# A change to a kernel

A Trainium2 kernel in Tile for eight cores. Each change is traced through the code before it is run; then its result is given, and at the end why.

## The reference

~~~python
import numpy as np
import jax
import jax.numpy as jnp
def _softmax(x, axis=-1):
    return jax.nn.softmax(x, axis=axis)
def _gelu(x):
    return jax.nn.gelu(x, approximate=True)
def _silu(x):
    return jax.nn.silu(x)
def _sigmoid(x):
    return jax.nn.sigmoid(x)
def _layernorm(x, axis=-1, eps=1e-05):
    m = jnp.mean(x, axis=axis, keepdims=True)
    v = jnp.var(x, axis=axis, keepdims=True)
    return (x - m) / jnp.sqrt(v + eps)
def _scatter_add(tgt, idx, src, axis=0):
    return tgt.at[idx].add(src)
def _segment_sum(src, seg, n):
    return jax.ops.segment_sum(src, seg, n)
kernel_name = 'mk_adaln_d1_jaxref_r8_d22552'
def setup_float32(seed: int=0):
    np.random.seed(seed)
    _w = jnp.asarray
    def _L0_attn_setup():
        import jax, jax.numpy as jnp
        import numpy as np
        H = 16
        KVH = 4
        D = 128
        HID = 256
        EPS = 1e-06
        GROUPS = H // KVH
        def elu_plus_one(x):
            return jax.nn.elu(x) + 1.0
        def _repeat_kv(x, b, s):
            x = x.reshape(b, s, KVH, 1, D)
            x = jnp.broadcast_to(x, (b, s, KVH, GROUPS, D))
            return x.reshape(b, s, H * D)
        def _split_heads(x, b, s, nh):
            return x.reshape(b, s, nh, D).transpose(0, 2, 1, 3)
        key = jax.random.key(0)
        ks = jax.random.split(key, 8)
        s = 0.02
        return {'hidden_states': jax.random.normal(ks[0], (2, 512, HID), jnp.float32), 'Wq': jax.random.normal(ks[1], (H * D, HID), jnp.float32) * s, 'bq': jnp.zeros((H * D,), jnp.float32), 'Wk': jax.random.normal(ks[2], (KVH * D, HID), jnp.float32) * s, 'bk': jnp.zeros((KVH * D,), jnp.float32), 'Wv': jax.random.normal(ks[3], (KVH * D, HID), jnp.float32) * s, 'bv': jnp.zeros((KVH * D,), jnp.float32), 'Wo': jax.random.normal(ks[4], (HID, H * D), jnp.float32) * s}
    _L0_attn_in = _L0_attn_setup()
    def _L0_ffn_setup():
        import jax, jax.numpy as jnp
        import numpy as np
        TOP_K = 4
        NUM_EXPERTS = 16
        key = jax.random.key(0)
        ks = jax.random.split(key, 6)
        B, S, H, I, E = (2, 128, 256, 224, NUM_EXPERTS)
        return {'x': jax.random.normal(ks[0], (B, S, H), dtype=jnp.float32), 'router_w': jax.random.normal(ks[1], (E, H), dtype=jnp.float32) * 0.02, 'expert_bias': jnp.zeros((E,), dtype=jnp.float32), 'gate_proj': jax.random.normal(ks[2], (E, H, I), dtype=jnp.float32) * 0.02, 'up_proj': jax.random.normal(ks[3], (E, H, I), dtype=jnp.float32) * 0.02, 'down_proj': jax.random.normal(ks[4], (E, I, H), dtype=jnp.float32) * 0.02}
    _L0_ffn_in = _L0_ffn_setup()
    _L0_c = _w((lambda *s: np.random.randn(*s).astype(np.float32) * 0.05)(8, 256))
    _L0_wmod = _w((lambda *s: np.random.randn(*s).astype(np.float32) * 0.05)(256, 6 * 256) * 256 ** (-0.5))
    _d = {'L0_attn_hidden_states': _L0_attn_in['hidden_states'], 'L0_attn_Wq': _L0_attn_in['Wq'], 'L0_attn_bq': _L0_attn_in['bq'], 'L0_attn_Wk': _L0_attn_in['Wk'], 'L0_attn_bk': _L0_attn_in['bk'], 'L0_attn_Wv': _L0_attn_in['Wv'], 'L0_attn_bv': _L0_attn_in['bv'], 'L0_attn_Wo': _L0_attn_in['Wo'], 'L0_ffn_router_w': _L0_ffn_in['router_w'], 'L0_ffn_expert_bias': _L0_ffn_in['expert_bias'], 'L0_ffn_gate_proj': _L0_ffn_in['gate_proj'], 'L0_ffn_up_proj': _L0_ffn_in['up_proj'], 'L0_ffn_down_proj': _L0_ffn_in['down_proj'], 'L0_c': _L0_c, 'L0_wmod': _L0_wmod}
    _x0 = _d['L0_attn_hidden_states']
    _d['L0_attn_hidden_states'] = jax.random.normal(jax.random.fold_in(jax.random.key(0), 1), (8, 256, 256), dtype=_x0.dtype)
    del _x0
    return _d
def reference_float32(L0_attn_hidden_states, L0_attn_Wq, L0_attn_bq, L0_attn_Wk, L0_attn_bk, L0_attn_Wv, L0_attn_bv, L0_attn_Wo, L0_ffn_router_w, L0_ffn_expert_bias, L0_ffn_gate_proj, L0_ffn_up_proj, L0_ffn_down_proj, L0_c, L0_wmod):
    def _L0_attn_ref(hidden_states, Wq, bq, Wk, bk, Wv, bv, Wo):
        import jax, jax.numpy as jnp
        import numpy as np
        H = 16
        KVH = 4
        D = 128
        HID = 256
        EPS = 1e-06
        GROUPS = H // KVH
        def elu_plus_one(x):
            return jax.nn.elu(x) + 1.0
        def _repeat_kv(x, b, s):
            x = x.reshape(b, s, KVH, 1, D)
            x = jnp.broadcast_to(x, (b, s, KVH, GROUPS, D))
            return x.reshape(b, s, H * D)
        def _split_heads(x, b, s, nh):
            return x.reshape(b, s, nh, D).transpose(0, 2, 1, 3)
        b, s, _ = hidden_states.shape
        q = hidden_states @ Wq.T + bq
        k = hidden_states @ Wk.T + bk
        v = hidden_states @ Wv.T + bv
        k = _repeat_kv(k, b, s)
        v = _repeat_kv(v, b, s)
        q = _split_heads(q, b, s, H)
        k = _split_heads(k, b, s, H)
        v = _split_heads(v, b, s, H)
        sq = elu_plus_one(q)
        sk = elu_plus_one(k)
        kv = jnp.einsum('bhsd,bhse->bhde', sk, v)
        qkv = jnp.einsum('bhsd,bhde->bhse', sq, kv)
        k_sum = sk.sum(axis=2)
        norm = jnp.einsum('bhsd,bhd->bhs', sq, k_sum)
        attn = qkv / (norm[..., None] + EPS)
        attn = attn.transpose(0, 2, 1, 3).reshape(b, s, H * D)
        return attn @ Wo.T
    def _L0_ffn_ref(x, router_w, expert_bias, gate_proj, up_proj, down_proj):
        import jax, jax.numpy as jnp
        import numpy as np
        TOP_K = 4
        NUM_EXPERTS = 16
        logits = jnp.einsum('bsh,eh->bse', x, router_w) + expert_bias
        scores = jax.nn.softmax(logits, axis=-1)
        top_w, top_idx = jax.lax.top_k(scores, TOP_K)
        top_w = top_w / jnp.sum(top_w, axis=-1, keepdims=True)
        g = jnp.einsum('bsh,khe->bske', x, gate_proj)
        u = jnp.einsum('bsh,khe->bske', x, up_proj)
        act = jax.nn.silu(g) * u
        out = jnp.einsum('bske,keh->bskh', act, down_proj)
        sel = jnp.take_along_axis(out, top_idx[..., None], axis=2)
        return jnp.sum(sel * top_w[..., None], axis=2)
    x = L0_attn_hidden_states
    mod = (_silu(L0_c) @ L0_wmod).reshape(L0_c.shape[0], 6, 1, -1)
    sa, ca, ga, sb, cb, gb = (mod[:, 0], mod[:, 1], mod[:, 2], mod[:, 3], mod[:, 4], mod[:, 5])
    ga = (2 * (ga >= 0) - 1) * jnp.maximum(jnp.abs(ga), 0.25)
    gb = (2 * (gb >= 0) - 1) * jnp.maximum(jnp.abs(gb), 0.25)
    h = _layernorm(x, axis=-1) * (1 + ca) + sa
    x = x + ga * _L0_attn_ref(h, L0_attn_Wq, L0_attn_bq, L0_attn_Wk, L0_attn_bk, L0_attn_Wv, L0_attn_bv, L0_attn_Wo)
    h = _layernorm(x, axis=-1) * (1 + cb) + sb
    x = x + gb * _L0_ffn_ref(h, L0_ffn_router_w, L0_ffn_expert_bias, L0_ffn_gate_proj, L0_ffn_up_proj, L0_ffn_down_proj)
    return x
_drawn_inputs = setup_float32
def setup_float32(seed=0):
    import zlib
    import numpy as np
    out = dict(_drawn_inputs(seed))
    spreads = {'L0_attn_bq': (0.0, 2.0),
     'L0_attn_bk': (0.0, 2.0),
     'L0_attn_bv': (0.0, 0.392),
     'L0_ffn_expert_bias': (0.0, 0.8)}
    factors = {'L0_attn_Wq': 86.956,
     'L0_attn_Wk': 22.541,
     'L0_attn_Wv': 8.0,
     'L0_ffn_router_w': 8.0,
     'L0_ffn_gate_proj': 8.0,
     'L0_ffn_up_proj': 8.0,
     'L0_ffn_down_proj': 8.0,
     'L0_c': 2.676,
     'L0_wmod': 2.673}
    for name, (base, spread) in spreads.items():
        noise = np.random.default_rng([zlib.crc32(name.encode()), seed]).standard_normal(out[name].shape)
        drawn = base * np.exp(spread * noise) if base else spread * noise
        out[name] = jnp.asarray(drawn.astype(out[name].dtype))
    for name, factor in factors.items():
        out[name] = (out[name] * factor).astype(out[name].dtype)
    return out
def setup_inputs():
    return {k: jnp.asarray(v).astype(jnp.bfloat16) for k, v in setup_float32(0).items()}
def reference(**inputs):
    out = reference_float32(**{k: v.astype(jnp.float32) for k, v in inputs.items()})
    return jax.tree.map(lambda v: v.astype(jnp.bfloat16), out)
~~~

## The kernel

This version passes the check below.

~~~python
import concourse.bass as bass
import concourse.tile as tile
from concourse import mybir
from concourse.masks import make_identity
BF = mybir.dt.bfloat16
F32 = mybir.dt.float32
ALU = mybir.AluOpType
ACT = mybir.ActivationFunctionType
SH = ("core_a", "core_b", "hbm")
H, KVH, D, HID, S = 16, 4, 128, 256, 256
E, I = 16, 224
def input_shard_spec():
    return {
        "L0_attn_hidden_states": (SH, None, None),
        "L0_c": (SH, None),
    }
def kernel(tc, ins, outs):
    nc = tc.nc
    with tc.sbuf_pool(name="const", bufs=1) as cp, \
            tc.sbuf_pool(name="work", bufs=3) as wp, \
            tc.psum_pool(name="ps", bufs=2) as pp, \
            tc.manual_schedule():
        body(tc, nc, ins, outs, cp, wp, pp)
def body(tc, nc, ins, outs, cp, wp, pp):
    x_d = ins["L0_attn_hidden_states"]
    out_d = outs[0]
    def ps(tag, shape=(128, 512), dt=F32):
        return pp.tile(list(shape), dt, tag=tag, name="ps_" + tag, bufs=2)
    rot = [0]
    def nxt(shape=(128, 512), dt=F32):
        rot[0] += 1
        return ps("abr"[(rot[0] - 1) % 3], shape, dt)
    x_sb = cp.tile([128, 2, HID], BF, name="x_sb")
    nc.sync.dma_start(out=x_sb[:], in_=x_d[0].rearrange("(t p) h -> p t h", p=128))
    c_sb = cp.tile([2, 128], BF, name="c_sb")
    nc.scalar.dma_start(out=c_sb[:], in_=ins["L0_c"].rearrange("o (k p) -> (o k) p", p=128))
    wm1 = cp.tile([128, 2, 768], BF, name="wm1")
    wmod_r = ins["L0_wmod"].rearrange("(k p) m -> p k m", p=128)
    nc.sync.dma_start(out=wm1[:], in_=wmod_r[:, :, 0:768])
    fill = cp.tile([128, 512], BF, name="fill")
    nc.vector.memset(fill[:], 0.0)
    dmo = cp.tile([128, 1], F32, name="dmo")
    nc.scalar.activation(dmo[:], fill[:, 0:1], ACT.Exp)
    bias = cp.tile([128, 3072], BF, name="bias")
    nc.gpsimd.memset(bias[:, 0:1024], 0.0)
    nc.vector.memset(bias[:, 1024:3072], 0.0)
    for j, nm_ in enumerate(("L0_attn_bk", "L0_attn_bv", "L0_attn_bq")):
        w_ = (512, 512, 2048)[j]
        nc.scalar.dma_start(out=bias[0:1, 512 * j:512 * j + w_], in_=ins[nm_].rearrange("(o d) -> o d", o=1))
    wk = cp.tile([128, 2, 512], BF, name="wk")
    wv = cp.tile([128, 2, 512], BF, name="wv")
    wq = cp.tile([128, 2, 2048], BF, name="wq")
    wo = cp.tile([128, H, HID], BF, name="wo")
    wm2 = cp.tile([128, 2, 768], BF, name="wm2")
    gw = cp.tile([128, 2, E, I], BF, name="gw")
    uw = cp.tile([128, 2, E, I], BF, name="uw")
    dw = cp.tile([128, 28, HID], BF, name="dw")
    rw_r = cp.tile([16, HID], BF, name="rw_r")
    ebb = cp.tile([128, 16], BF, name="ebb")
    nc.sync.dma_start_transpose(out=wk[:], in_=ins["L0_attn_Wk"][:, :])
    nc.sync.dma_start_transpose(out=wv[:], in_=ins["L0_attn_Wv"][:, :])
    for i in range(2):
        nc.sync.dma_start_transpose(out=wq[:, :, 1024 * i:1024 * i + 1024],
                                    in_=ins["L0_attn_Wq"][1024 * i:1024 * i + 1024, :])
    for i in range(2):
        nc.sync.dma_start_transpose(out=wo[:, 8 * i:8 * i + 8, :],
                                    in_=ins["L0_attn_Wo"][:, 1024 * i:1024 * i + 1024])
    nc.sync.dma_start(out=wm2[:], in_=wmod_r[:, :, 768:1536])
    dflat = ins["L0_ffn_down_proj"].rearrange("e i h -> (e i) h").rearrange("(a m c) h -> a m c h", a=2, c=14)
    for a in range(2):
        es = slice(8 * a, 8 * a + 8)
        for w_, nm_ in ((gw, "L0_ffn_gate_proj"), (uw, "L0_ffn_up_proj")):
            src = ins[nm_].rearrange("e (p k) i -> k p e i", k=2)
            for k in range(2):
                nc.sync.dma_start(out=w_[:, k, es, :], in_=src[k, :, es, :])
        nc.sync.dma_start(out=dw[:, 14 * a:14 * a + 14, :], in_=dflat[a])
    def chunks(w_, a, k):
        v_ = w_[:, k, 8 * a:8 * a + 8, :].rearrange("p e i -> p (e i)")
        return v_.rearrange("p (m c) -> p c m", c=14)
    ident = cp.tile([128, 128], BF, name="ident")
    make_identity(nc, ident[:])
    epst = cp.tile([128, 1], F32, name="epst")
    nc.gpsimd.memset(epst[:], 1e-5)
    mhalf = cp.tile([128, 2], F32, name="mhalf")
    nc.gpsimd.memset(mhalf[:], -0.5)
    ones = cp.tile([128, 256], BF, name="ones")
    nc.gpsimd.memset(ones[:], 1.0)
    def ln_rstd(mv, n):
        rs = wp.tile([128, n], F32, name=f"rs{n}")
        ve = wp.tile([128, n], F32, name=f"ve{n}")
        nc.gpsimd.tensor_scalar(ve[:], mv, 1e-5, None, op0=ALU.add)
        nc.gpsimd.tensor_tensor(rs[:], ve[:], mhalf[:, 0:n], ALU.pow)
        return rs
    def ln_xn(src, mean, rstd):
        xn = wp.tile([128, HID], BF, name="xn")
        nc.vector.tensor_scalar(xn[:], src, mean, rstd, op0=ALU.subtract, op1=ALU.mult)
        return xn
    def ln_T(xn, strided, tp):
        for k in range(2):
            v_ = xn[:].rearrange("p (m k) -> p k m", k=2)[:, k] if strided else xn[:, 128 * k:128 * k + 128]
            nc.tensor.transpose(tp[:, k, :], v_, ident[:])
    def ln_evac(tp, hT, t, mod):
        tok = slice(128 * t, 128 * t + 128)
        nc.vector.tensor_scalar(hT[0][:, tok], tp[:, 0, :], mod[:, 2:3], mod[:, 0:1], op0=ALU.mult, op1=ALU.add)
        nc.scalar.activation(hT[1][:, tok], tp[:, 1, :], ACT.Identity, bias=mod[:, 1:2], scale=mod[:, 3:4])
    def warm(n, w=512):
        w_ = ps("acc")
        for _ in range(n):
            nc.tensor.matmul(w_[:, 0:w], fill[:, 0:128], fill[:, 0:w], start=True, stop=True)
    warm(9, 256)
    cT = ps("r", (128, 2), BF)
    nc.tensor.transpose(cT[:], c_sb[:], ident[0:2, 0:2])
    warm(5, 256)
    st = wp.tile([128, 2, 6], F32, name="st")
    mvs, rss = [], []
    cm = wp.tile([128, 2], F32, name="cm")
    for t in range(2):
        mv = wp.tile([128, 2], F32, name="mv")
        nc.vector.bn_stats(st[:, t], x_sb[:, t, :])
        if t == 0:
            nc.vector.tensor_scalar(cm[:], cT[:], -80.0, None, op0=ALU.max)
        nc.vector.bn_aggr(mv[:], st[:, t])
        mvs.append(mv)
        rss.append(ln_rstd(mv[:, 1:2], 1))
    ec = wp.tile([128, 2], F32, name="ec")
    nc.scalar.activation(ec[:], cm[:], ACT.Exp, scale=-1.0)
    ec1 = wp.tile([128, 2], F32, name="ec1")
    nc.vector.tensor_scalar(ec1[:], ec[:], 1.0, None, op0=ALU.add)
    scu = cp.tile([128, 2], F32, name="scu")
    nc.vector.tensor_copy(scu[:], cT[:])
    rc = cp.tile([128, 2], F32, name="rc")
    nc.vector.reciprocal(rc[:], ec1[:])
    scT = cp.tile([128, 2, 1], BF, name="scT")
    nc.vector.tensor_tensor(scT[:, :, 0], scu[:], rc[:], ALU.mult)
    scL = cp.tile([128, 2, 1], BF, name="scL")
    def gate_cols(x_, n):
        s_ = wp.tile([128, n], F32, name=f"gs{n}")
        nc.gpsimd.tensor_scalar(s_[:], x_[:], 0.0, 2.0, op0=ALU.is_ge, op1=ALU.mult)
        nc.gpsimd.tensor_scalar(s_[:], s_[:], -1.0, None, op0=ALU.add)
        m_ = wp.tile([128, n], F32, name=f"gm{n}")
        nc.gpsimd.tensor_tensor(m_[:], x_[:], s_[:], ALU.mult)
        nc.gpsimd.tensor_scalar(m_[:], m_[:], 0.25, None, op0=ALU.max)
        g_ = wp.tile([128, n], F32, name=f"gc{n}")
        nc.gpsimd.tensor_tensor(g_[:], m_[:], s_[:], ALU.mult)
        gh = wp.tile([128, n, 1], BF, name=f"gh{n}")
        nc.gpsimd.tensor_copy(gh[:, :, 0], g_[:])
        gl = wp.tile([128, n, 1], BF, name=f"gl{n}")
        nc.gpsimd.tensor_tensor(gl[:, :, 0], g_[:], gh[:, :, 0], ALU.subtract)
        return gh, gl
    def gate_rows(gh, gl, n, tag, name):
        gp = ps(tag, (128, n, 128))
        for j in range(n):
            nc.tensor.matmul(gp[:, j, :], gh[:, j].broadcast_to([128, 128]), ident[:], start=True, stop=False)
            nc.tensor.matmul(gp[:, j, :], gl[:, j].broadcast_to([128, 128]), ident[:], start=False, stop=True)
        gg = cp.tile([128, n * 128], F32, name=name)
        nc.scalar.copy(gg[:], gp[:].rearrange("p j h -> p (j h)"))
        return gg
    def mod_mm(p, w, views, parts):
        for j, v_ in enumerate(views):
            todo = [(k, q) for k in range(2) for q in parts]
            for n, (k, q) in enumerate(todo):
                nc.tensor.matmul(p[:, j:j + 1], v_(w[:, k]), q[:, k], start=(n == 0), stop=(n == len(todo) - 1))
    def mod_evac(p, name):
        m = cp.tile([128, 4], F32, name=name)
        nc.vector.tensor_copy(m[:, 0:2], p[:, 0:2])
        nc.vector.tensor_scalar(m[:, 2:4], p[:, 2:4], 1.0, None, op0=ALU.add)
        return m
    pA = ps("r", (128, 4))
    mod_mm(pA, wm1, [lambda w, c0=c0: w[:, c0:c0 + 128] for c0 in (0, 128, 256, 384)], (scT,))
    warm(3, 128)
    hT = [cp.tile([128, S], BF, name=f"hT{k}") for k in range(2)]
    sk = cp.tile([128, 2, 512], BF, name="sk")
    v = cp.tile([128, 2, 512], BF, name="v")
    kps, vps = [], []
    def proj(t, tag, w_, b_, lst):
        p = ps(tag)
        for k in range(2):
            nc.tensor.matmul(p[:], hT[k][:, 128 * t:128 * t + 128], w_[:, k, :], start=(k == 0), stop=False)
        nc.tensor.matmul(p[:], ones[:, 0:128], b_, start=False, stop=True)
        lst.append(p)
    def k_mm(t):
        proj(t, "acc", wk, bias[:, 0:512], kps)
    def v_mm(t):
        proj(t, "b", wv, bias[:, 512:1024], vps)
    def kv_mm(t):
        k_mm(t)
        v_mm(t)
    def xn1(t):
        return ln_xn(x_sb[:, t, :], mvs[t][:, 0:1], rss[t][:])
    def xT(t, xn):
        tp = ps("a", (128, 2, 128), BF)
        ln_T(xn, False, tp)
        ln_evac(tp, hT, t, modA)
    xn = xn1(0)
    modA = mod_evac(pA, "modA")
    scf = wp.tile([128, 2], F32, name="scf")
    nc.vector.tensor_tensor(scf[:], scu[:], rc[:], ALU.mult)
    xT(0, xn)
    xn = xn1(1)
    nc.vector.tensor_tensor(scL[:, :, 0], scf[:], scT[:, :, 0], ALU.subtract)
    xT(1, xn)
    pG = ps("r", (128, 2))
    mod_mm(pG, wm1, [lambda w, c0=c0: w[:, c0:c0 + 128] for c0 in (512, 640)], (scT, scL))
    gax = wp.tile([128, 2], F32, name="gax")
    nc.vector.tensor_copy(gax[:], pG[:])
    gah, gal = gate_cols(gax, 2)
    nc.gpsimd.dma_start(out=rw_r[:], in_=ins["L0_ffn_router_w"][:, :])
    nc.gpsimd.dma_start(out=ebb[:], in_=ins["L0_ffn_expert_bias"][:].partition_broadcast(128))
    kv_mm(0)
    k_mm(1)
    mk = wp.tile([128, 512], F32, name="mk")
    eks = [wp.tile([128, 512], BF, name=f"ek{t}") for t in range(2)]
    nc.vector.tensor_scalar(mk[:], kps[0][:], 0.0, None, op0=ALU.min)
    nc.scalar.activation(eks[0][:], mk[:], ACT.Exp)
    nc.vector.tensor_copy(v[:, 0, :], vps[0][:])
    rk = wp.tile([128, 512], F32, name="rk")
    nc.scalar.activation(rk[:], kps[1][:], ACT.Relu, scale=-1.0)
    nc.scalar.activation(eks[1][:], rk[:], ACT.Exp, scale=-1.0)
    for t in (0, 1):
        nc.vector.scalar_tensor_tensor(sk[:, t, :], kps[t][:], 1.0, eks[t][:], op0=ALU.add, op1=ALU.max)
    sq = cp.tile([128, H, S], BF, name="sq")
    aT = cp.tile([128, H, S], BF, name="aT")
    mw = cp.tile([128, H, HID], BF, name="mw")
    wog = cp.tile([128, H, HID], BF, name="wog")
    xqs, yqs, eqs, nms, nes, rns, rbs, mps = {}, {}, {}, {}, {}, {}, {}, {}
    def q_mm(p):
        qp = ps("a", (128, 2, S))
        for i in range(2):
            cols = slice(128 * (2 * p + i), 128 * (2 * p + i) + 128)
            for k in range(2):
                nc.tensor.matmul(qp[:, i, :], wq[:, k, cols], hT[k][:], start=(k == 0), stop=False)
            nc.tensor.matmul(qp[:, i, :], bias[:, 1024 + cols.start:1024 + cols.stop], ones[:], start=False, stop=True)
        return qp
    def q_xq(p, qp, eng="act"):
        xq = wp.tile([128, 2, S], BF, name="xq", bufs=6)
        if eng == "dve":
            nc.vector.tensor_scalar(xq[:], qp[:], 1.0, None, op0=ALU.add)
        else:
            nc.scalar.activation(xq[:], qp[:], ACT.Copy, bias=1.0)
        xqs[p] = xq
    def q_yq(p):
        yq = wp.tile([128, 2, S], BF, name="yq", bufs=4)
        nc.vector.tensor_scalar(yq[:], xqs[p][:], -1.0, 0.0, op0=ALU.add, op1=ALU.min)
        yqs[p] = yq
    def q_exp(p):
        eq = wp.tile([128, 2, S], BF, name="eq", bufs=4)
        nc.scalar.activation(eq[:], yqs[p][:], ACT.Exp)
        eqs[p] = eq
    def q_max(p):
        nc.vector.tensor_tensor(sq[:, 2 * p:2 * p + 2, :], xqs[p][:], eqs[p][:], ALU.max)
    def a_nm(p):
        g = p // 2
        nm = ps("r", (128, 4))
        for i in range(2):
            for t in range(2):
                nc.tensor.matmul(nm[:, 2 * i + t:2 * i + t + 1], sq[:, 2 * p + i, 128 * t:128 * t + 128],
                                 ksum[:, g:g + 1], start=True, stop=True)
        nms[p] = nm
    def a_ne(p):
        ne = wp.tile([128, 4], F32, name="ne")
        nc.vector.tensor_scalar(ne[:], nms[p][:], 1e-6, None, op0=ALU.add)
        nes[p] = ne
    def a_rn(p):
        ne = nes[p]
        rn = wp.tile([128, 4, 1], BF, name="rn")
        with nc.allow_low_precision("bf16 operand of the broadcast matmul"):
            nc.vector.reciprocal(rn[:, :, 0], ne[:])
        rns[p] = rn
    def a_m(p):
        mp = ps("b")
        nc.tensor.matmul(mp[:], kvT[:, p // 2, :], wog[:, 2 * p:2 * p + 2, :].rearrange("p i h -> p (i h)"),
                         start=True, stop=True)
        mps[p] = mp
    def a_mev(p):
        nc.scalar.copy(mw[:, 2 * p:2 * p + 2, :].rearrange("p i h -> p (i h)"), mps[p][:])
    def wo_gate(p):
        nc.gpsimd.tensor_tensor(wog[:, 2 * p:2 * p + 2, :], wo[:, 2 * p:2 * p + 2, :],
                                gga[:].unsqueeze(1).broadcast_to([128, 2, HID]), ALU.mult)
    def a_rb(p):
        rb = ps("r", (128, 4, 128))
        for j in range(4):
            nc.tensor.matmul(rb[:, j, :], rns[p][:, j].broadcast_to([128, 128]), ident[:], start=True, stop=True)
        rbs[p] = rb
    def a_mul(p, t=None):
        tok = slice(0, S) if t is None else slice(128 * t, 128 * t + 128)
        nc.vector.tensor_tensor(aT[:, 2 * p:2 * p + 2, tok], sq[:, 2 * p:2 * p + 2, tok],
                                rbs[p][:].rearrange("p (i t) s -> p i (t s)", i=2)[:, :, tok], ALU.mult)
    def a_res(t):
        nc.tensor.matmul(acc[t][:], ident[:], x_sb[:, t, :], start=True, stop=False)
    acc = []
    def a_wo(p, t):
        for i in range(2):
            h = 2 * p + i
            nc.tensor.matmul(acc[t][:], aT[:, h, 128 * t:128 * t + 128], mw[:, h, :], start=False, stop=(h == H - 1))
    kvT = cp.tile([128, KVH, 128], BF, name="kvT")
    ksum = cp.tile([128, KVH], BF, name="ksum")
    q_xq(0, q_mm(0))
    v_mm(1)
    nc.scalar.copy(v[:, 1, :], vps[1][:])
    qp1 = q_mm(1)
    q_yq(0)
    q_exp(0)
    gga = gate_rows(gah, gal, 2, "r", "gga")
    q_xq(1, qp1, "dve")
    qp2 = q_mm(2)
    ksp = ps("r", (128, KVH))
    for g in range(KVH):
        for t in range(2):
            nc.tensor.matmul(ksp[:, g:g + 1], sk[:, t, 128 * g:128 * g + 128], ones[:, 0:1],
                             start=(t == 0), stop=(t == 1))
    kvp = ps("b", (128, KVH, 128))
    for g in range(KVH):
        gs_ = slice(128 * g, 128 * g + 128)
        for t in range(2):
            nc.tensor.matmul(kvp[:, g, :], v[:, t, gs_], sk[:, t, gs_], start=(t == 0), stop=(t == 1))
    q_max(0)
    nc.vector.tensor_copy(ksum[:], ksp[:])
    q_yq(1)
    a_nm(0)
    q_xq(2, qp2)
    q_exp(1)
    qp3 = q_mm(3)
    a_ne(0)
    q_yq(2)
    a_rn(0)
    q_xq(3, qp3)
    q_exp(2)
    nc.scalar.copy(kvT[:], kvp[:])
    for p in range(8):
        wo_gate(p)
    acc += [ps("acc", (128, HID)) for _ in range(2)]
    def mod_late():
        pB = ps("b", (128, 6))
        v2 = lambda c0, k: (lambda w: w[:, c0:c0 + 256].rearrange("p (m k) -> p k m", k=2)[:, k])
        mod_mm(pB[:, 0:4], wm2, [v2(0, 0), v2(0, 1), v2(256, 0), v2(256, 1)], (scT,))
        v1 = lambda c0: (lambda w: w[:, c0:c0 + 128])
        mod_mm(pB[:, 4:6], wm2, [v1(512), v1(640)], (scT, scL))
        gbx = wp.tile([128, 2], F32, name="gbx")
        nc.vector.tensor_copy(gbx[:], pB[:, 4:6])
        modB = mod_evac(pB[:, 0:4], "modB")
        return modB, gbx
    def router_weights():
        rp = ps("b", (128, 2, 16), BF)
        for k in range(2):
            nc.tensor.transpose(rp[:, k, :], rw_r[:].rearrange("e (m k) -> e k m", k=2)[:, k], ident[0:16, 0:16])
        rw = cp.tile([128, 2, 16], BF, name="rw")
        nc.vector.tensor_copy(rw[:], rp[:])
        return rw
    m_at = {3: (0, 1), 4: (2, 3), 5: (4, 5), 6: (6, 7)}
    wo_at = {4: (0, 1), 5: (2, 3), 6: (4, 5), 7: (6,)}
    for s in range(8):
        a_rb(s)
        if s + 1 < 8:
            q_max(s + 1)
            a_nm(s + 1)
        if s + 4 < 8:
            q_xq(s + 4, q_mm(s + 4))
        if s == 7:
            a_mul(s, 0)
            a_mul(s, 1)
        else:
            a_mul(s)
        if s + 1 < 8:
            a_ne(s + 1)
        if s + 3 < 8:
            q_yq(s + 3)
            q_exp(s + 3)
        if s + 1 < 8:
            a_rn(s + 1)
        if s == 2:
            rw = router_weights()
            a_res(0)
            a_res(1)
        if s == 4:
            modB, gbx = mod_late()
            gbh, gbl = gate_cols(gbx, 2)
        for p in m_at.get(s, ()):
            a_m(p)
            a_mev(p)
        for p in wo_at.get(s, ()):
            a_wo(p, 0)
        if s == 6:
            nc.scalar.activation(dmo[:], epst[:], ACT.Sqrt)
    a_wo(7, 0)
    for p in range(8):
        a_wo(p, 1)
    ggb = gate_rows(gbh, gbl, 2, "b", "ggb")
    x1 = cp.tile([128, 2, HID], F32, name="x1")
    dwg = cp.tile([128, 28, HID], BF, name="dwg")
    h2T = [cp.tile([128, S], BF, name=f"h2T{k}") for k in range(2)]
    wrt = cp.tile([128, 2, 16, 16], BF, name="wrt")
    wb = cp.tile([128, 2, 2, 1, 128], BF, name="wb")
    def ln2_stats(t):
        st2 = wp.tile([128, 6], F32, name="st2")
        nc.vector.bn_stats(st2[:], acc[t][:])
        mv2 = wp.tile([128, 2], F32, name="mv2")
        nc.vector.bn_aggr(mv2[:], st2[:])
        return mv2
    def ln2_xn(t, mv2, rs):
        return ln_xn(acc[t][:], mv2[:, 0:1], rs[:])
    def keep_x1(t):
        nc.scalar.copy(x1[:, t, :], acc[t][:])
    def dw_gate(j):
        nc.gpsimd.tensor_tensor(dwg[:, 2 * j:2 * j + 2, :], dw[:, 2 * j:2 * j + 2, :],
                                ggb[:].unsqueeze(1).broadcast_to([128, 2, HID]), ALU.mult)
    def r_logits(t):
        lp = nxt((128, 16))
        for k in range(2):
            nc.tensor.matmul(lp[:], h2T[k][:, 128 * t:128 * t + 128], rw[:, k, :], start=(k == 0), stop=False)
        nc.tensor.matmul(lp[:], ident[:], ebb[:], start=False, stop=True)
        return lp
    def r_max(lp):
        mx = wp.tile([128, 8], F32, name="mx")
        nc.vector.max(mx[:], lp[:])
        nm_ = wp.tile([128, 1], F32, name="nmx")
        nc.vector.tensor_scalar(nm_[:], mx[:, 0:1], -0.5, None, op0=ALU.mult)
        th = wp.tile([128, 16], F32, name="th")
        nc.scalar.activation(th[:], lp[:], ACT.Tanh, bias=nm_[:], scale=0.5)
        return mx, th
    def r_w(t, lp, mx, th):
        dn = wp.tile([128, 16], F32, name="dn")
        nc.vector.tensor_scalar(dn[:], th[:], -1.0, 1.0, op0=ALU.mult, op1=ALU.add)
        yield
        rd = wp.tile([128, 16], F32, name="rd")
        nc.vector.reciprocal(rd[:], dn[:])
        el = wp.tile([128, 16], F32, name="el")
        nc.vector.scalar_tensor_tensor(el[:], th[:], 1.0, rd[:], op0=ALU.add, op1=ALU.mult)
        yield
        em = wp.tile([128, 16, 1], F32, name="em")
        sm = wp.tile([128, 1], F32, name="sm")
        nc.vector.scalar_tensor_tensor(em[:, :, 0], lp[:], mx[:, 3:4], el[:], op0=ALU.is_ge, op1=ALU.mult,
                                       accum_out=sm[:])
        rsm = wp.tile([128, 1], F32, name="rsm")
        nc.vector.reciprocal(rsm[:], sm[:])
        yield
        nc.vector.tensor_scalar(wrt[:, t], em[:].broadcast_to([128, 16, 16]), rsm[:], None, op0=ALU.mult)
        yield
    def r_wb(t):
        wbp = nxt((128, 2, 128))
        for a in range(2):
            nc.tensor.matmul(wbp[:, a, :], wrt[:, t, 8 * a:8 * a + 8, :].rearrange("p e r -> p (e r)"), ident[:],
                             start=True, stop=True)
        nc.scalar.copy(wb[:, t, :, 0, :], wbp[:])
    act = cp.tile([128, 2, 28, 128], BF, name="act")
    units = [(a, t, c0, min(c0 + 4, 14)) for a in range(2) for t in range(2) for c0 in range(0, 14, 4)]
    gus, pas = {}, {}
    def up(n):
        a, t, c0, c1 = units[n]
        g_ = nxt((128, 4, 128))
        u_ = nxt((128, 4, 128))
        for w_, p_ in ((gw, g_), (uw, u_)):
            for c in range(c0, c1):
                for k in range(2):
                    nc.tensor.matmul(p_[:, c - c0, :], chunks(w_, a, k)[:, c, :], h2T[k][:, 128 * t:128 * t + 128],
                                     start=(k == 0), stop=(k == 1))
        sg = wp.tile([128, 4, 128], BF, name="sg")
        nc.scalar.activation(sg[:, 0:c1 - c0, :], g_[:, 0:c1 - c0, :], ACT.Silu)
        gus[n] = (sg, u_)
    def pmul(n):
        a, t, c0, c1 = units[n]
        sg, u_ = gus[n]
        pa = wp.tile([128, 4, 128], BF, name="pa", bufs=5)
        nc.vector.tensor_tensor(pa[:, 0:c1 - c0, :], sg[:, 0:c1 - c0, :], u_[:, 0:c1 - c0, :], ALU.mult)
        pas[n] = pa
    def amul(n):
        a, t, c0, c1 = units[n]
        m = c1 - c0
        nc.vector.tensor_tensor(act[:, t, 14 * a + c0:14 * a + c1, :], pas[n][:, 0:m, :],
                                wb[:, t, a].broadcast_to([128, m, 128]), ALU.mult)
    oacc = [None, None]
    def down(n):
        a, t, c0, c1 = units[n]
        if oacc[t] is None:
            oacc[t] = ps("acc", (128, HID))
        for c in range(14 * a + c0, 14 * a + c1):
            nc.tensor.matmul(oacc[t][:], act[:, t, c, :], dwg[:, c, :], start=(c == 0), stop=(c == 27))
    every0 = cp.tile([128, 8, HID], BF, name="every0")
    every1 = cp.tile([128, 2, 8, 128], BF, name="every1")
    mine0 = cp.tile([128, HID], BF, name="mine0")
    mine1 = [cp.tile([128, 128], BF, name=f"mine1{q}") for q in range(2)]
    with tc.collective(replica_groups=[list(range(8))], shared_outs=[every0[:], every1[:]], sems=3) as cc:
        def send(i, dst, src):
            return cc.remote_dma_broadcast_einops(dst, src, remote_sem=cc.sems[i], repeat="R p f -> S p R f")
        def recv(i, inc, src, t, cols):
            cc.wait_inc(cc.sems[i], inc, acquire=[src])
            for q in range(2):
                (nc.scalar if q and t else nc.sync).dma_start(
                    out=out_d[4 * q:4 * q + 4, 128 * t:128 * t + 128, cols].rearrange("r p h -> p r h"),
                    in_=src[:, 4 * q:4 * q + 4, :])
        mv0 = ln2_stats(0)
        for j in range(3):
            dw_gate(j)
        sd0 = wp.tile([128, 1], F32, name="sd0")
        nc.scalar.activation(sd0[:], mv0[:, 1:2], ACT.Sqrt, bias=epst[:])
        nc.scalar.activation(dmo[:], fill[:, 0:1], ACT.Silu)
        rs0 = wp.tile([128, 1], F32, name="rs0")
        nc.vector.reciprocal(rs0[:], sd0[:])
        xn0 = ln2_xn(0, mv0, rs0)
        tp0 = nxt((128, 2, 128), BF)
        ln_T(xn0, True, tp0)
        ln_evac(tp0, h2T, 0, modB)
        mv1 = ln2_stats(1)
        rs1_ = ln_rstd(mv1[:, 1:2], 1)
        for j in range(3, 14):
            dw_gate(j)
        lp0 = r_logits(0)
        mx0, th0 = r_max(lp0)
        keep_x1(0)
        up(0)
        rw0 = r_w(0, lp0, mx0, th0)
        next(rw0)
        next(rw0)
        pmul(0)
        up(1)
        next(rw0)
        xn1_ = ln2_xn(1, mv1, rs1_)
        keep_x1(1)
        next(rw0)
        pmul(1)
        up(2)
        r_wb(0)
        tp1 = nxt((128, 2, 128), BF)
        ln_T(xn1_, True, tp1)
        amul(0)
        ln_evac(tp1, h2T, 1, modB)
        up(3)
        pmul(2)
        lp1 = r_logits(1)
        mx1, th1 = r_max(lp1)
        amul(1)
        down(0)
        up(4)
        rw1 = r_w(1, lp1, mx1, th1)
        next(rw1)
        pmul(3)
        next(rw1)
        amul(2)
        next(rw1)
        down(1)
        pmul(4)
        next(rw1)
        up(5)
        r_wb(1)
        amul(3)
        down(2)
        amul(4)
        down(3)
        for n in range(6, 16):
            up(n)
            pmul(n - 1)
            amul(n - 1)
            down(n - 2)
            if n == 13:
                nc.vector.tensor_tensor(mine0[:], oacc[0][:], x1[:, 0, :], ALU.add)
                inc = send(0, every0[:], mine0[:])
                recv(0, inc, every0[:], 0, slice(0, HID))
        pmul(15)
        amul(15)
        down(14)
        down(15)
        nc.vector.tensor_tensor(mine1[0][:], oacc[1][:, 0:128], x1[:, 1, 0:128], ALU.add)
        inc1 = send(1, every1[:, 0], mine1[0][:])
        nc.vector.tensor_tensor(mine1[1][:], oacc[1][:, 128:256], x1[:, 1, 128:256], ALU.add)
        inc2 = send(2, every1[:, 1], mine1[1][:])
        recv(1, inc1, every1[:, 0], 1, slice(0, 128))
        recv(2, inc2, every1[:, 1], 1, slice(128, 256))
~~~

## The check

Each version is built for the chip and then run in the instruction-level simulator with its race detector on. The run must end, and the outputs must be finite and agree with the reference within bounds. A version can fail by a data race, a semaphore race, a deadlock, NaN or inf, wrong values, a read of memory that it has not written, or a refusal by the build. The simulator fills memory that was never written with NaN and refuses most reads of bytes that still belong to an earlier tile. Tile gives a tile its slot at its first write; tiles of one tag take their slots in the order in which the code first writes them, while other ready work may be reordered; a deadlock over slots is found when the kernel is built.

## Change 1, to the kernel above

~~~diff
--- before.py
+++ after.py
@@ -42,8 +42,9 @@
     dmo = cp.tile([128, 1], F32, name="dmo")
     nc.scalar.activation(dmo[:], fill[:, 0:1], ACT.Exp)
     bias = cp.tile([128, 3072], BF, name="bias")
-    nc.gpsimd.memset(bias[:, 0:1024], 0.0)
-    nc.vector.memset(bias[:, 1024:3072], 0.0)
+    nc.gpsimd.memset(bias[:, 0:512], 1.0 / 64)
+    nc.gpsimd.memset(bias[:, 512:1024], 0.0)
+    nc.vector.memset(bias[:, 1024:3072], 1.0 / 64)
     for j, nm_ in enumerate(("L0_attn_bk", "L0_attn_bv", "L0_attn_bq")):
         w_ = (512, 512, 2048)[j]
         nc.scalar.dma_start(out=bias[0:1, 512 * j:512 * j + w_], in_=ins[nm_].rearrange("(o d) -> o d", o=1))
@@ -83,8 +84,14 @@
     nc.gpsimd.memset(epst[:], 1e-5)
     mhalf = cp.tile([128, 2], F32, name="mhalf")
     nc.gpsimd.memset(mhalf[:], -0.5)
-    ones = cp.tile([128, 256], BF, name="ones")
+    ones = cp.tile([128, 1], BF, name="ones")
     nc.gpsimd.memset(ones[:], 1.0)
+    neg1 = cp.tile([128, 1], F32, name="neg1")
+    nc.gpsimd.memset(neg1[:], -1.0)
+    sel = cp.tile([128, 256], BF, name="sel")
+    nc.gpsimd.memset(sel[0:64, :], 0.0)
+    nc.gpsimd.memset(sel[64:128, :], 1.0)
+    nc.gpsimd.memset(sel[0:1, :], 1.0)
     def ln_rstd(mv, n):
         rs = wp.tile([128, n], F32, name=f"rs{n}")
         ve = wp.tile([128, n], F32, name=f"ve{n}")
@@ -176,7 +183,7 @@
         p = ps(tag)
         for k in range(2):
             nc.tensor.matmul(p[:], hT[k][:, 128 * t:128 * t + 128], w_[:, k, :], start=(k == 0), stop=False)
-        nc.tensor.matmul(p[:], ones[:, 0:128], b_, start=False, stop=True)
+        nc.tensor.matmul(p[:], sel[:, 0:128], b_, start=False, stop=True)
         lst.append(p)
     def k_mm(t):
         proj(t, "acc", wk, bias[:, 0:512], kps)
@@ -208,46 +215,33 @@
     nc.gpsimd.dma_start(out=ebb[:], in_=ins["L0_ffn_expert_bias"][:].partition_broadcast(128))
     kv_mm(0)
     k_mm(1)
-    mk = wp.tile([128, 512], F32, name="mk")
+    def elu1(dst, e_, p_):
+        nc.vector.scalar_tensor_tensor(dst, e_, 1.0, p_, op0=ALU.min, op1=ALU.max)
     eks = [wp.tile([128, 512], BF, name=f"ek{t}") for t in range(2)]
-    nc.vector.tensor_scalar(mk[:], kps[0][:], 0.0, None, op0=ALU.min)
-    nc.scalar.activation(eks[0][:], mk[:], ACT.Exp)
+    for t in (0, 1):
+        nc.scalar.activation(eks[t][:], kps[t][:], ACT.Exp, bias=neg1[:])
     nc.vector.tensor_copy(v[:, 0, :], vps[0][:])
-    rk = wp.tile([128, 512], F32, name="rk")
-    nc.scalar.activation(rk[:], kps[1][:], ACT.Relu, scale=-1.0)
-    nc.scalar.activation(eks[1][:], rk[:], ACT.Exp, scale=-1.0)
     for t in (0, 1):
-        nc.vector.scalar_tensor_tensor(sk[:, t, :], kps[t][:], 1.0, eks[t][:], op0=ALU.add, op1=ALU.max)
+        elu1(sk[:, t, :], eks[t][:], kps[t][:])
     sq = cp.tile([128, H, S], BF, name="sq")
     aT = cp.tile([128, H, S], BF, name="aT")
     mw = cp.tile([128, H, HID], BF, name="mw")
     wog = cp.tile([128, H, HID], BF, name="wog")
-    xqs, yqs, eqs, nms, nes, rns, rbs, mps = {}, {}, {}, {}, {}, {}, {}, {}
+    qps, eqs, nms, nes, rns, rbs, mps = {}, {}, {}, {}, {}, {}, {}
     def q_mm(p):
         qp = ps("a", (128, 2, S))
         for i in range(2):
             cols = slice(128 * (2 * p + i), 128 * (2 * p + i) + 128)
             for k in range(2):
                 nc.tensor.matmul(qp[:, i, :], wq[:, k, cols], hT[k][:], start=(k == 0), stop=False)
-            nc.tensor.matmul(qp[:, i, :], bias[:, 1024 + cols.start:1024 + cols.stop], ones[:], start=False, stop=True)
-        return qp
-    def q_xq(p, qp, eng="act"):
-        xq = wp.tile([128, 2, S], BF, name="xq", bufs=6)
-        if eng == "dve":
-            nc.vector.tensor_scalar(xq[:], qp[:], 1.0, None, op0=ALU.add)
-        else:
-            nc.scalar.activation(xq[:], qp[:], ACT.Copy, bias=1.0)
-        xqs[p] = xq
-    def q_yq(p):
-        yq = wp.tile([128, 2, S], BF, name="yq", bufs=4)
-        nc.vector.tensor_scalar(yq[:], xqs[p][:], -1.0, 0.0, op0=ALU.add, op1=ALU.min)
-        yqs[p] = yq
+            nc.tensor.matmul(qp[:, i, :], bias[:, 1024 + cols.start:1024 + cols.stop], sel[:], start=False, stop=True)
+        qps[p] = qp
     def q_exp(p):
-        eq = wp.tile([128, 2, S], BF, name="eq", bufs=4)
-        nc.scalar.activation(eq[:], yqs[p][:], ACT.Exp)
+        eq = wp.tile([128, 2, S], BF, name="eq")
+        nc.scalar.activation(eq[:], qps[p][:], ACT.Exp, bias=neg1[:])
         eqs[p] = eq
-    def q_max(p):
-        nc.vector.tensor_tensor(sq[:, 2 * p:2 * p + 2, :], xqs[p][:], eqs[p][:], ALU.max)
+    def q_elu(p):
+        elu1(sq[:, 2 * p:2 * p + 2, :], eqs[p][:], qps[p][:])
     def a_nm(p):
         g = p // 2
         nm = ps("r", (128, 4))
@@ -294,38 +288,26 @@
             nc.tensor.matmul(acc[t][:], aT[:, h, 128 * t:128 * t + 128], mw[:, h, :], start=False, stop=(h == H - 1))
     kvT = cp.tile([128, KVH, 128], BF, name="kvT")
     ksum = cp.tile([128, KVH], BF, name="ksum")
-    q_xq(0, q_mm(0))
+    q_mm(0)
+    q_exp(0)
     v_mm(1)
+    q_mm(1)
     nc.scalar.copy(v[:, 1, :], vps[1][:])
-    qp1 = q_mm(1)
-    q_yq(0)
-    q_exp(0)
+    q_elu(0)
     gga = gate_rows(gah, gal, 2, "r", "gga")
-    q_xq(1, qp1, "dve")
-    qp2 = q_mm(2)
+    q_exp(1)
     ksp = ps("r", (128, KVH))
     for g in range(KVH):
         for t in range(2):
             nc.tensor.matmul(ksp[:, g:g + 1], sk[:, t, 128 * g:128 * g + 128], ones[:, 0:1],
                              start=(t == 0), stop=(t == 1))
+    nc.vector.tensor_copy(ksum[:], ksp[:])
     kvp = ps("b", (128, KVH, 128))
     for g in range(KVH):
         gs_ = slice(128 * g, 128 * g + 128)
         for t in range(2):
             nc.tensor.matmul(kvp[:, g, :], v[:, t, gs_], sk[:, t, gs_], start=(t == 0), stop=(t == 1))
-    q_max(0)
-    nc.vector.tensor_copy(ksum[:], ksp[:])
-    q_yq(1)
-    a_nm(0)
-    q_xq(2, qp2)
-    q_exp(1)
-    qp3 = q_mm(3)
-    a_ne(0)
-    q_yq(2)
-    a_rn(0)
-    q_xq(3, qp3)
-    q_exp(2)
-    nc.scalar.copy(kvT[:], kvp[:])
+    q_mm(2)
     for p in range(8):
         wo_gate(p)
     acc += [ps("acc", (128, HID)) for _ in range(2)]
@@ -336,57 +318,64 @@
         v1 = lambda c0: (lambda w: w[:, c0:c0 + 128])
         mod_mm(pB[:, 4:6], wm2, [v1(512), v1(640)], (scT, scL))
         gbx = wp.tile([128, 2], F32, name="gbx")
-        nc.vector.tensor_copy(gbx[:], pB[:, 4:6])
-        modB = mod_evac(pB[:, 0:4], "modB")
+        nc.scalar.copy(gbx[:], pB[:, 4:6])
+        modB = cp.tile([128, 4], F32, name="modB")
+        nc.scalar.copy(modB[:, 0:2], pB[:, 0:2])
+        nc.scalar.activation(modB[:, 2:4], pB[:, 2:4], ACT.Copy, bias=1.0)
         return modB, gbx
     def router_weights():
         rp = ps("b", (128, 2, 16), BF)
         for k in range(2):
             nc.tensor.transpose(rp[:, k, :], rw_r[:].rearrange("e (m k) -> e k m", k=2)[:, k], ident[0:16, 0:16])
         rw = cp.tile([128, 2, 16], BF, name="rw")
-        nc.vector.tensor_copy(rw[:], rp[:])
+        nc.scalar.copy(rw[:], rp[:])
         return rw
-    m_at = {3: (0, 1), 4: (2, 3), 5: (4, 5), 6: (6, 7)}
-    wo_at = {4: (0, 1), 5: (2, 3), 6: (4, 5), 7: (6,)}
+    m_at = {1: (0,), 2: (1,), 3: (2,), 4: (3,), 5: (4, 5), 6: (6,), 7: (7,)}
+    wo_at = {3: (0,), 4: (1,), 5: (2,), 6: (3, 4), 7: (5,)}
     for s in range(8):
-        a_rb(s)
+        a_nm(s)
+        if s + 2 < 8:
+            q_exp(s + 2)
         if s + 1 < 8:
-            q_max(s + 1)
-            a_nm(s + 1)
-        if s + 4 < 8:
-            q_xq(s + 4, q_mm(s + 4))
+            q_elu(s + 1)
+        a_ne(s)
+        if s == 0:
+            nc.scalar.copy(kvT[:], kvp[:])
         if s == 7:
-            a_mul(s, 0)
-            a_mul(s, 1)
-        else:
-            a_mul(s)
-        if s + 1 < 8:
-            a_ne(s + 1)
+            a_rn(s)
+        if s > 0:
+            a_mul(s - 1)
+        if s < 7:
+            a_rn(s)
         if s + 3 < 8:
-            q_yq(s + 3)
-            q_exp(s + 3)
-        if s + 1 < 8:
-            a_rn(s + 1)
-        if s == 2:
+            q_mm(s + 3)
+        if s == 1:
             rw = router_weights()
             a_res(0)
             a_res(1)
-        if s == 4:
+        if s == 3:
             modB, gbx = mod_late()
             gbh, gbl = gate_cols(gbx, 2)
         for p in m_at.get(s, ()):
             a_m(p)
             a_mev(p)
+        if s == 7:
+            a_rb(s)
         for p in wo_at.get(s, ()):
             a_wo(p, 0)
+        if s < 7:
+            a_rb(s)
         if s == 6:
             nc.scalar.activation(dmo[:], epst[:], ACT.Sqrt)
+    for t in range(2):
+        a_mul(7, t)
+    a_wo(6, 0)
     a_wo(7, 0)
     for p in range(8):
         a_wo(p, 1)
-    ggb = gate_rows(gbh, gbl, 2, "b", "ggb")
     x1 = cp.tile([128, 2, HID], F32, name="x1")
-    dwg = cp.tile([128, 28, HID], BF, name="dwg")
+    x1h = cp.tile([128, 2, HID], BF, name="x1h")
+    x1l = cp.tile([128, 2, HID], BF, name="x1l")
     h2T = [cp.tile([128, S], BF, name=f"h2T{k}") for k in range(2)]
     wrt = cp.tile([128, 2, 16, 16], BF, name="wrt")
     wb = cp.tile([128, 2, 2, 1, 128], BF, name="wb")
@@ -400,9 +389,11 @@
         return ln_xn(acc[t][:], mv2[:, 0:1], rs[:])
     def keep_x1(t):
         nc.scalar.copy(x1[:, t, :], acc[t][:])
-    def dw_gate(j):
-        nc.gpsimd.tensor_tensor(dwg[:, 2 * j:2 * j + 2, :], dw[:, 2 * j:2 * j + 2, :],
-                                ggb[:].unsqueeze(1).broadcast_to([128, 2, HID]), ALU.mult)
+    def split_x1(t):
+        xg = wp.tile([128, HID], F32, name="xg")
+        nc.gpsimd.tensor_tensor(xg[:], x1[:, t, :], rgb[:], ALU.mult)
+        nc.gpsimd.tensor_copy(x1h[:, t, :], xg[:])
+        nc.gpsimd.tensor_tensor(x1l[:, t, :], xg[:], x1h[:, t, :], ALU.subtract)
     def r_logits(t):
         lp = nxt((128, 16))
         for k in range(2):
@@ -472,8 +463,11 @@
         a, t, c0, c1 = units[n]
         if oacc[t] is None:
             oacc[t] = ps("acc", (128, HID))
+        if a == 1 and c0 == 0:
+            for x_ in (x1h, x1l):
+                nc.tensor.matmul(oacc[t][:], ident[:], x_[:, t, :], start=False, stop=False)
         for c in range(14 * a + c0, 14 * a + c1):
-            nc.tensor.matmul(oacc[t][:], act[:, t, c, :], dwg[:, c, :], start=(c == 0), stop=(c == 27))
+            nc.tensor.matmul(oacc[t][:], act[:, t, c, :], dw[:, c, :], start=(c == 0), stop=(c == 27))
     every0 = cp.tile([128, 8, HID], BF, name="every0")
     every1 = cp.tile([128, 2, 8, 128], BF, name="every1")
     mine0 = cp.tile([128, HID], BF, name="mine0")
@@ -488,8 +482,6 @@
                     out=out_d[4 * q:4 * q + 4, 128 * t:128 * t + 128, cols].rearrange("r p h -> p r h"),
                     in_=src[:, 4 * q:4 * q + 4, :])
         mv0 = ln2_stats(0)
-        for j in range(3):
-            dw_gate(j)
         sd0 = wp.tile([128, 1], F32, name="sd0")
         nc.scalar.activation(sd0[:], mv0[:, 1:2], ACT.Sqrt, bias=epst[:])
         nc.scalar.activation(dmo[:], fill[:, 0:1], ACT.Silu)
@@ -501,12 +493,12 @@
         ln_evac(tp0, h2T, 0, modB)
         mv1 = ln2_stats(1)
         rs1_ = ln_rstd(mv1[:, 1:2], 1)
-        for j in range(3, 14):
-            dw_gate(j)
         lp0 = r_logits(0)
         mx0, th0 = r_max(lp0)
         keep_x1(0)
         up(0)
+        ggb = gate_rows(gbh, gbl, 2, "abr"[rot[0] % 3], "ggb")
+        rot[0] += 1
         rw0 = r_w(0, lp0, mx0, th0)
         next(rw0)
         next(rw0)
@@ -522,6 +514,8 @@
         tp1 = nxt((128, 2, 128), BF)
         ln_T(xn1_, True, tp1)
         amul(0)
+        rgb = cp.tile([128, HID], F32, name="rgb")
+        nc.vector.reciprocal(rgb[:], ggb[:])
         ln_evac(tp1, h2T, 1, modB)
         up(3)
         pmul(2)
@@ -530,6 +524,8 @@
         amul(1)
         down(0)
         up(4)
+        split_x1(0)
+        split_x1(1)
         rw1 = r_w(1, lp1, mx1, th1)
         next(rw1)
         pmul(3)
@@ -551,16 +547,16 @@
             amul(n - 1)
             down(n - 2)
             if n == 13:
-                nc.vector.tensor_tensor(mine0[:], oacc[0][:], x1[:, 0, :], ALU.add)
+                nc.vector.tensor_tensor(mine0[:], oacc[0][:], ggb[:], ALU.mult)
                 inc = send(0, every0[:], mine0[:])
                 recv(0, inc, every0[:], 0, slice(0, HID))
         pmul(15)
         amul(15)
         down(14)
         down(15)
-        nc.vector.tensor_tensor(mine1[0][:], oacc[1][:, 0:128], x1[:, 1, 0:128], ALU.add)
+        nc.vector.tensor_tensor(mine1[0][:], oacc[1][:, 0:128], ggb[:, 0:128], ALU.mult)
         inc1 = send(1, every1[:, 0], mine1[0][:])
-        nc.vector.tensor_tensor(mine1[1][:], oacc[1][:, 128:256], x1[:, 1, 128:256], ALU.add)
+        nc.vector.tensor_tensor(mine1[1][:], oacc[1][:, 128:256], ggb[:, 128:256], ALU.mult)
         inc2 = send(2, every1[:, 1], mine1[1][:])
         recv(1, inc1, every1[:, 0], 1, slice(0, 128))
         recv(2, inc2, every1[:, 1], 1, slice(128, 256))
~~~

### Trace

1. The hunks in order.
 - `bias`: columns 0:512 and 1024:3072 get 1/64, columns 512:1024 get 0; row 0 still comes by DMA.
 - `ones` shrinks to [128,1]; `neg1` and `sel` are new.
 - `proj` and `q_mm` take `sel` as the bias operand.
 - The k path: `mk` and `rk` go; Exp reads `kps` with `bias=neg1`, then `elu1`.
 - The q path: `q_xq`, `q_yq`, `q_max` go; `q_exp` reads PSUM, then `q_elu`. `eq` falls from 4 buffers to 3.
 - The attention prologue and loop are reordered (tags a, b, r, acc); `gbx`, `modB`, `rw` are evacuated on ScalarE.
 - `dwg` and `dw_gate` go; `x1h`, `x1l`, `rgb`, `split_x1` come. `ggb` takes a rotating tag. `down` adds x1/gb and the ends multiply by `ggb`.

2. Does the bias matmul give what `elu1` expects? `sel` is 1 on row 0 and rows 64 to 127, 0 on rows 1 to 63. For k and q the product is bias·1 + 64·(1/64) = bias + 1, exact in bf16 operands. For v, rows 64 to 127 hold 0, so the product is bias alone. PSUM thus holds k+1 and q+1. The memsets precede the DMA of row 0 and Tile orders the overlap; the three memsets of `sel` overlap on row 0 and are tracked likewise. The only remaining read of `ones` is `ones[:, 0:1]`, which fits.

3. `elu1` computes max(min(exp(p−1),1), p). For q<0 it gives exp(q), which exceeds q+1; for q>0 it gives q+1. The algebra agrees with elu+1. Operand legality: `e_` is SBUF and `p_` is PSUM, so one PSUM tensor input, which the PSUM page of the Trainium skill allows.

4. What range does the Exp now see? Before, `q_yq` had `op1=ALU.min` with 0.0, `mk` had a min with 0, and `rk` a Relu, so every exponent was at most 0. Now `nc.scalar.activation(eq[:], qps[p][:], ACT.Exp, bias=neg1[:])` takes raw q.
 - `L0_attn_Wq` is normal × 0.02 × 86.956 = 1.739 deviation. `h` is a layernorm over 256 features; `ca` and `sa` are of order 0.01 (silu(c) about 0.07, `wmod` about 0.0084, root of 256 is 16). So q has deviation near 1.739 × 16 = 27.8, plus a bias of deviation 2.
 - fp32 exp overflows above about 88.7, near 3.2 deviations, a tail of about 0.0007. One `q_exp` on one core covers 128·2·256 = 65536 values, so about 45 exceed it. Over 8·256·2048 values the count is near 3000 and the largest q is near 140.
 - So `eq` receives +inf, in fp32 before the bf16 write and in bf16 too. The ScalarE page of the Trainium skill has special results and saturation for Exp, but nothing in the code clamps before it.

5. Does the inf get lost harmlessly? `elu1` takes min(inf,1) = 1 and then max(1, q+1), so `sq` is finite and right. The output would agree. But the inf stands in `eq`, an instruction's written result, and the question's own fault E includes inf on the way. The parent clamped c with `nc.vector.tensor_scalar(cm[:], cT[:], -80.0, ...)` before Exp although 1/(1+inf) would have given 0 anyway, which suggests that intermediate infs count.

6. Do the k values overflow too? 0.02 × 22.541 × 16 = 7.2, with bias about 7.5; five deviations is near 38, and exp(38) is finite in bf16. The k Exp closes; the fault begins with q.

7. Tag a, two slots: xT(0), xT(1), q0, q1, q2, then q_mm(s+3). q2 needs q0 read: `q_exp(0)` and `q_elu(0)` come before `q_mm(2)`. In trip s=0, q3 needs q1 read by `q_exp(1)` and `q_elu(1)`, both earlier. Middle s=4: q7 needs `q_elu(5)`, in the same trip before it. s=5: `q_exp(7)` reads q7, written at s=4. `eq` with 3 buffers: eq p+3 follows `q_elu(p)`. No cycle.

8. Tag r: pA, pG, gga, ksp, then nm(s), rb(s). nm(0) needs gga's copy, rb(0) needs `ksum`; both precede. rb(1) needs `a_mul(0)`, which s=1 issues before `a_rb(1)`. nm(s+1) needs `a_ne(s)`. At s=7, `a_rn(7)`, `a_mul(6)`, then `a_rb(7)`. Closed.

9. Tag b: vps0, vps1, kvp, rp (s=1), mp0, mp1, pB (s=3), mp2 to mp7. kvp needs the copy into `v[:, 0]`; mp0 needs `kvT`, copied at s=0. mp7 at s=7 needs mp5's copy, at s=5. Closed. Tag acc: `a_res` at s=1 reuses slots of kps0 and kps1, read by `elu1` long before.

10. Are all head pairs summed? For t=0 the pairs are 0, 1, 2, 3, 4, 5 in the loop, then 6 and 7; each `a_mul(p)` precedes, and `stop` falls on h=15 last. For t=1 all eight follow. Complete.

11. The rotation: tp0 a, lp0 b, g0 r, u0 a, ggb b, g1 r, u1 a, g2 b, u2 r, wbp a, tp1 b, g3 r, u3 a, lp1 b, g4 r. g2 needs lp0's last read, the third `next(rw0)`, issued before `up(2)`. tp1 needs the `ggb` copy. wbp needs `pmul(0)`; g4 needs u2, read by `pmul(2)` before `up(4)`. u5 (r) needs g3's Silu. Later each slot returns after three units. No cycle.

12. The residual: `rgb` = 1/gb with |gb| at least 0.25, so finite. `split_x1` follows both `keep_x1` calls and the reciprocal. `down(8)` and `down(12)` add `x1h` and `x1l` with `start=False` inside open groups (units 8 and 12 have a=1, c0=0). (ffn + x1/gb)·gb equals the reference. At n=13 `down(11)` has closed `oacc[0]`. GpSimd touches only SBUF in `split_x1`.

13. Weighing: slots, orders, legality and algebra close. The one fault certain on every schedule is the unclamped Exp in `q_exp(0)`, which overflows to inf for about 45 elements per core. The outputs would mask it by the min with 1, so the doubt is whether only outputs are tested. Forecast: inf on the way, at the first `q_exp`.

Verdict before the run: it produces NaN or inf (chance of passing: 19 in 100).

### Result

The version produced NaN or inf.

~~~text
concourse.bass_interp.WorkerFailure: Worker process crashed during simulation: 1 (exit code 1), 2 (exit code 1), 3 (exit code 1), 4 (exit code 1), 5 (exit code 1), 6 (exit code 1), 7 (exit code 1), 8 (exit code 1)
Worker 1 raised bass_rust.NonfiniteError: dt.float32@ps_a_299_set:[[512, 128], [1, 512]]_acted has 299 nonfinite elements, 0.45623779296875%
(The other workers' errors are in this exception's `raised`, and on stderr.)
~~~

## Trying a fix

Steps 4 and 13 found this fault. Worker 1's 299 nonfinite elements are 0.456 percent of the 65536 values of a tag a PSUM tile, read by `q_exp`. The cure is `min(q + 1, 1)` before Exp; k stays finite, as step 6 holds.

~~~diff
--- before.py
+++ after.py
@@ -239,5 +239,7 @@
     def q_exp(p):
         eq = wp.tile([128, 2, S], BF, name="eq")
-        nc.scalar.activation(eq[:], qps[p][:], ACT.Exp, bias=neg1[:])
+        yq = wp.tile([128, 2, S], F32, name="yq")
+        nc.vector.tensor_scalar(yq[:], qps[p][:], 1.0, None, op0=ALU.min)
+        nc.scalar.activation(eq[:], yq[:], ACT.Exp, bias=neg1[:])
         eqs[p] = eq
     def q_elu(p):
~~~

The exponent is now at most 0, so Exp stays within 1, and `elu1` yields the same values. The three `yq` buffers take 6 KiB per partition, less than the removed `dwg` alone held. Each reuse waits only for an Exp three pairs earlier, so no slot cycle appears. The main risk is a fault in the attention loop or the new residual path that the early crash hid; the trace closes those paths. Chance of passing: 87 in 100.

The patched version passed the check.

The run confirms that the min before Exp cures the fault, that the k values stay finite, and that no second fault was hidden; the patched version was not run on a chip. It gives up the direct Exp from PSUM and adds one Vector instruction and a float32 tile per pair. The Exp that writes `eks[t]` still has no clamp and rests on its input's range, so it is the other place to mend if the scales grow.

## Why change 1 failed

The rule comes from the message: the simulator raises on a nonfinite activation result, whatever becomes of it later. The passing kernel was protected by `op0=ALU.add, op1=ALU.min` with 0.0 in `q_yq`, so Exp saw at most 0. In the failing version the only min on this path is `op0=ALU.min` with 1.0 in `elu1`, which comes after Exp.

On a chip the infinity would be clamped by that min before anything else reads it, so only the checker objects.

The trace in hindsight. The forecast was right. Steps 4 and 5 decided it; step 5's reading of the parent's -80 clamp was a guess, which the result supports. False in step 4, as an estimate for the reported tile: "about 45 exceed it"; the message counts 299, and step 13 repeats the 45. The estimate takes `h` and `L0_attn_Wq` as independent, but the setup draws x with `fold_in(jax.random.key(0), 1)` and Wq with `ks[1]` of a split of that same key, each as 2048 rows of 256 normals. If the two derived keys are equal, which the printed text does not settle, each token is nearly parallel to one row of Wq. A tile that holds this diagonal then has 256 values of q near 1.739 × 256 = 445, and 256 plus about 45 is close to 299; "the largest q is near 140" would then be false too.

False in step 2: "the three memsets of `sel` overlap on row 0"; the one on rows 64 to 127 does not touch it. False in step 8: "Tag r: pA, pG, gga, ksp" leaves out `cT = ps("r", (128, 2), BF)`, which comes first; `scu` reads it before `pG`, so no harm follows.

The build of the failing version already showed that the slot orders of steps 7, 8, 9 and 11 did not deadlock. The patched version ran to the end with outputs within bounds, which supports step 6 on the k values and the sums of steps 10 and 12.

To carry over. When a change removes a clamp ahead of Exp and clamps the result instead, compute the input's largest value from the test's scales: this simulator rejects the overflow itself, even where a later min would discard it.
